# Moving the last batch's slot-table scatter from the attention block into the experts block, with the table operands held in outer memory and the shared-weight loads and splits reordered

A Trainium2 kernel in raw Bass, reviewed for correctness before it was run.

## The reference

~~~python
import numpy as np
import jax
import jax.numpy as jnp
def _softmax(x, axis=-1):
    return jax.nn.softmax(x, axis=axis)
def _gelu(x):
    return jax.nn.gelu(x, approximate=True)
def _silu(x):
    return jax.nn.silu(x)
def _sigmoid(x):
    return jax.nn.sigmoid(x)
def _layernorm(x, axis=-1, eps=1e-05):
    m = jnp.mean(x, axis=axis, keepdims=True)
    v = jnp.var(x, axis=axis, keepdims=True)
    return (x - m) / jnp.sqrt(v + eps)
def _scatter_add(tgt, idx, src, axis=0):
    return tgt.at[idx].add(src)
def _segment_sum(src, seg, n):
    return jax.ops.segment_sum(src, seg, n)
kernel_name = 'mk_decoder_postln_d1_seqx_r4_336016'
def setup_inputs(seed: int=0):
    np.random.seed(seed)
    _w = jnp.asarray
    def _rec_inputs():
        import jax
        import jax.numpy as jnp
        _rk = jax.random.key(seed)
        x = 7.22e-05 + 1 * jax.random.normal(jax.random.fold_in(_rk, 1), (16, 256, 512), jnp.float32)
        _lenS = 256 - jax.random.randint(jax.random.fold_in(_rk, 7), (16,), 0, max(1, 256 // 4) + 1, jnp.int32)
        _lenS2 = 256 - jax.random.randint(jax.random.fold_in(_rk, 8), (16,), 0, max(1, 256 // 4) + 1, jnp.int32)
        _ctx_512P = jax.random.normal(jax.random.fold_in(_rk, 11), (16, 16, 128), jnp.float32)
        _ctx_512c = jax.random.dirichlet(jax.random.fold_in(_rk, 511), 0.3 * jnp.ones((16,), jnp.float32), (16, 256))
        _ctx_512t = jnp.einsum('bsk,bkd->bsd', _ctx_512c, _ctx_512P)
        _ctx_512t = _ctx_512t * jax.lax.rsqrt(jnp.mean(jnp.square(_ctx_512t)) + 1e-12) * 0.953939
        ctx_512 = -0.000514642 + 1.00011 * (_ctx_512t + 0.3 * jax.random.normal(jax.random.fold_in(_rk, 611), (16, 256, 128), jnp.float32))
        return (x, ctx_512)
    x, ctx_512 = _rec_inputs()
    def _L0_attn_setup():
        import jax, jax.numpy as jnp
        import numpy as np
        E = 512
        H = 3
        key = jax.random.key(seed)
        ks = jax.random.split(key, 6)
        B, N = (4, 512)
        x = jax.random.normal(ks[0], (B, N, E), dtype=jnp.float32)
        Wq = jax.random.normal(ks[1], (H, E, E), dtype=jnp.float32) * 0.02
        Wk = jax.random.normal(ks[2], (H, E, E), dtype=jnp.float32) * 0.02
        Wv = jax.random.normal(ks[3], (H, E, E), dtype=jnp.float32) * 0.02
        fc_w = jax.random.normal(ks[4], (E, E), dtype=jnp.float32) * 0.02
        fc_b = jax.random.normal(ks[5], (E,), dtype=jnp.float32) * 0.02
        return {'x': x, 'Wq': Wq, 'Wk': Wk, 'Wv': Wv, 'fc_w': fc_w, 'fc_b': fc_b}
    _L0_attn_all = _L0_attn_setup()
    _L0_attn_in = {k: v for k, v in _L0_attn_all.items() if k in ('Wq', 'Wk', 'Wv', 'fc_w', 'fc_b')}
    del _L0_attn_all
    def _L0_xattn_setup():
        import jax, jax.numpy as jnp
        import numpy as np
        B, S, H, NH, L = (2, 512, 512, 16, 128)
        HD = H // NH
        key = jax.random.key(seed)
        k1, k2, k3, k4, k5 = jax.random.split(key, 5)
        scale = 0.02
        return {'q': jax.random.normal(k1, (B, S, H), dtype=jnp.float32), 'latent_kv': jax.random.normal(k2, (B, S, L), dtype=jnp.float32), 'Wq': jax.random.normal(k3, (H, H), dtype=jnp.float32) * scale, 'Wkv_expand': jax.random.normal(k4, (2 * H, L), dtype=jnp.float32) * scale, 'Wout': jax.random.normal(k5, (H, H), dtype=jnp.float32) * scale}
    _L0_xattn_all = _L0_xattn_setup()
    _L0_xattn_in = {k: v for k, v in _L0_xattn_all.items() if k in ('Wq', 'Wkv_expand', 'Wout')}
    del _L0_xattn_all
    def _L0_ffn_setup():
        import jax, jax.numpy as jnp
        import numpy as np
        H = 512
        F = 352
        E = 64
        TOP_K = 6
        CAP = 128
        SCALE = 1.0
        F_SH = 2 * F
        B, S = (1, 512)
        key = jax.random.key(seed)
        ks = jax.random.split(key, 8)
        s = 0.02
        return {'hidden_states': jax.random.normal(ks[0], (B, S, H), jnp.float32), 'gate_w': jax.random.normal(ks[1], (E, H), jnp.float32) * s, 'w_gate': jax.random.normal(ks[2], (E, H, F), jnp.float32) * s, 'w_up': jax.random.normal(ks[3], (E, H, F), jnp.float32) * s, 'w_down': jax.random.normal(ks[4], (E, F, H), jnp.float32) * s, 'sh_gate': jax.random.normal(ks[5], (F_SH, H), jnp.float32) * s, 'sh_up': jax.random.normal(ks[6], (F_SH, H), jnp.float32) * s, 'sh_down': jax.random.normal(ks[7], (H, F_SH), jnp.float32) * s}
    _L0_ffn_all = _L0_ffn_setup()
    _L0_ffn_in = {k: v for k, v in _L0_ffn_all.items() if k in ('gate_w', 'w_gate', 'w_up', 'w_down', 'sh_gate', 'sh_up', 'sh_down')}
    del _L0_ffn_all
    return {'x': x, 'ctx_512': ctx_512, 'L0_attn_Wq': _L0_attn_in['Wq'], 'L0_attn_Wk': _L0_attn_in['Wk'], 'L0_attn_Wv': _L0_attn_in['Wv'], 'L0_attn_fc_w': _L0_attn_in['fc_w'], 'L0_attn_fc_b': _L0_attn_in['fc_b'], 'L0_xattn_Wq': _L0_xattn_in['Wq'], 'L0_xattn_Wkv_expand': _L0_xattn_in['Wkv_expand'], 'L0_xattn_Wout': _L0_xattn_in['Wout'], 'L0_ffn_gate_w': _L0_ffn_in['gate_w'], 'L0_ffn_w_gate': _L0_ffn_in['w_gate'], 'L0_ffn_w_up': _L0_ffn_in['w_up'], 'L0_ffn_w_down': _L0_ffn_in['w_down'], 'L0_ffn_sh_gate': _L0_ffn_in['sh_gate'], 'L0_ffn_sh_up': _L0_ffn_in['sh_up'], 'L0_ffn_sh_down': _L0_ffn_in['sh_down']}
def reference(x, ctx_512, L0_attn_Wq, L0_attn_Wk, L0_attn_Wv, L0_attn_fc_w, L0_attn_fc_b, L0_xattn_Wq, L0_xattn_Wkv_expand, L0_xattn_Wout, L0_ffn_gate_w, L0_ffn_w_gate, L0_ffn_w_up, L0_ffn_w_down, L0_ffn_sh_gate, L0_ffn_sh_up, L0_ffn_sh_down):
    import jax
    import jax.numpy as jnp
    def _L0_attn_ref(x, Wq, Wk, Wv, fc_w, fc_b):
        import jax, jax.numpy as jnp
        import numpy as np
        E = 512
        H = 3
        Q = jnp.einsum('bne,hde->hbnd', x, Wq)
        K = jnp.einsum('bne,hde->hbnd', x, Wk)
        V = jnp.einsum('bne,hde->hbnd', x, Wv)
        scale = 1.0 / jnp.sqrt(jnp.float32(E))
        scores = jnp.einsum('hbnd,hbmd->hbnm', Q, K) * scale
        w = jax.nn.softmax(scores, axis=2)
        attn = jnp.einsum('hbnm,hbmd->hbnd', w, V)
        mean = jnp.mean(attn, axis=0)
        return mean @ fc_w.T + fc_b
    def _L0_xattn_ref(q, latent_kv, Wq, Wkv_expand, Wout):
        import jax, jax.numpy as jnp
        import numpy as np
        B, S, H, NH, L = (2, 512, 512, 16, 128)
        HD = H // NH
        b, sq, _ = q.shape
        sk = latent_kv.shape[1]
        qp = q @ Wq.T
        kv = latent_kv @ Wkv_expand.T
        k, v = jnp.split(kv, 2, axis=-1)
        qh = qp.reshape(b, sq, NH, HD).transpose(0, 2, 1, 3)
        kh = k.reshape(b, sk, NH, HD).transpose(0, 2, 1, 3)
        vh = v.reshape(b, sk, NH, HD).transpose(0, 2, 1, 3)
        inv_sqrt_d = 1.0 / jnp.sqrt(jnp.float32(HD))
        scores = jnp.einsum('bhqd,bhkd->bhqk', qh, kh) * inv_sqrt_d
        causal = jnp.tril(jnp.ones((sq, sk), dtype=bool))
        scores = jnp.where(causal, scores, jnp.finfo(scores.dtype).min)
        attn = jax.nn.softmax(scores, axis=-1)
        out = jnp.einsum('bhqk,bhkd->bhqd', attn, vh)
        out = out.transpose(0, 2, 1, 3).reshape(b, sq, H)
        return out @ Wout.T
    def _L0_ffn_ref(hidden_states, gate_w, w_gate, w_up, w_down, sh_gate, sh_up, sh_down):
        import jax, jax.numpy as jnp
        import numpy as np
        H = 512
        F = 352
        E = 64
        TOP_K = 6
        CAP = 128
        SCALE = 1.0
        F_SH = 2 * F
        B, S = (1, 512)
        b, s, _ = hidden_states.shape
        x = hidden_states.reshape(-1, H)
        T = x.shape[0]
        logits = x.astype(jnp.float32) @ gate_w.astype(jnp.float32).T
        scores = jax.nn.softmax(logits, axis=-1)
        topk_w, topk_idx = jax.lax.top_k(scores, TOP_K)
        topk_w = topk_w * SCALE
        eid = topk_idx.reshape(-1)
        x_exp = jnp.repeat(x, TOP_K, axis=0)
        order = jnp.argsort(eid)
        eid_s = eid[order]
        counts = jnp.bincount(eid, length=E)
        starts = jnp.cumsum(counts) - counts
        pos = jnp.arange(T * TOP_K) - starts[eid_s]
        valid = pos < CAP
        pos_c = jnp.where(valid, pos, CAP)
        buf = jnp.zeros((E, CAP + 1, H), x.dtype).at[eid_s, pos_c].set(x_exp[order])
        g = jax.nn.silu(jnp.einsum('ech,ehf->ecf', buf, w_gate))
        u = jnp.einsum('ech,ehf->ecf', buf, w_up)
        d = jnp.einsum('ecf,efh->ech', g * u, w_down)
        out_s = jnp.where(valid[:, None], d[eid_s, pos_c], 0.0)
        out_exp = jnp.zeros_like(out_s).at[order].set(out_s)
        y = jnp.einsum('tkh,tk->th', out_exp.reshape(T, TOP_K, H), topk_w)
        y = y.astype(x.dtype).reshape(b, s, H)
        gs = jax.nn.silu(hidden_states @ sh_gate.T)
        us = hidden_states @ sh_up.T
        y = y + gs * us @ sh_down.T
        return y
    x = _layernorm(x + _L0_attn_ref(x, L0_attn_Wq, L0_attn_Wk, L0_attn_Wv, L0_attn_fc_w, L0_attn_fc_b), axis=-1)
    x = _layernorm(x + _L0_xattn_ref(x, ctx_512, L0_xattn_Wq, L0_xattn_Wkv_expand, L0_xattn_Wout), axis=-1)
    x = _layernorm(x + _L0_ffn_ref(x, L0_ffn_gate_w, L0_ffn_w_gate, L0_ffn_w_up, L0_ffn_w_down, L0_ffn_sh_gate, L0_ffn_sh_up, L0_ffn_sh_down), axis=-1)
    return x
_drawn_inputs = setup_inputs
def setup_inputs(seed=0):
    import zlib
    import numpy as np
    out = dict(_drawn_inputs(seed))
    spreads = {}
    factors = {'L0_attn_Wq': 8.0,
     'L0_attn_Wk': 8.0,
     'L0_attn_Wv': 7.444,
     'L0_attn_fc_w': 7.383,
     'L0_attn_fc_b': 2.756,
     'L0_xattn_Wq': 8.0,
     'L0_ffn_gate_w': 8.0,
     'L0_ffn_w_gate': 8.0,
     'L0_ffn_w_up': 8.0,
     'L0_ffn_w_down': 8.0}
    for name, (base, spread) in spreads.items():
        noise = np.random.default_rng([zlib.crc32(name.encode()), seed]).standard_normal(out[name].shape)
        drawn = base * np.exp(spread * noise) if base else spread * noise
        out[name] = jnp.asarray(drawn.astype(out[name].dtype))
    for name, factor in factors.items():
        out[name] = (out[name] * factor).astype(out[name].dtype)
    return out
~~~

## The kernel before

This version passed the check below.

Parts that the change does not touch are left out, as marked.

~~~python
import math
from contextlib import ExitStack
import concourse.bass as bass
from concourse import mybir
F32 = mybir.dt.float32
F16 = mybir.dt.float16
U32 = mybir.dt.uint32
ALU = mybir.AluOpType
ACT = mybir.ActivationFunctionType
AX = mybir.AxisListType
P = 128
B, N, E = 16, 256, 512
T = B * N
H = 3
NH, HD, L = 16, 32, 128
NX, F, TOPK, CAP = 64, 352, 6, 128
FS = 2 * F
EC = E // P
NB = N // P
FC = 3
F_START = [0, P, F - P]
SC6 = 6
S_START = [0, P, 2 * P, 3 * P, 4 * P, FS - P]
EPS = 1e-5
W_SCALE = 64.0
SLOTS = NX * CAP
DUMMY = T
NO_SLOT = 16384.0
PASSES = [(0, 0), (0, 1), (1, 0)]
class Memory:
    def __init__(self, nc, stack):
        self.nc, self.stack = nc, stack
    def sb(self, name, shape, dt):
        return self.stack.enter_context(self.nc.sbuf_tensor(name, shape, dt))
    def ps(self, name, shape, dt):
        return self.stack.enter_context(self.nc.psum_tensor(name, shape, dt))
    def sem(self, name):
        return self.nc.alloc_semaphore(name)
class Loads:
    def __init__(self, m, wf, weights, stage, shared):
        self.wf, self.weights, self.stage, self.shared = wf, weights, stage, shared
        self.w_in = {(k, s): m.sem(f"{k}{s}_in") for k in wf for s in range(2)}
        self.shared_in = {k: m.sem(f"{k}_in") for k in ("SG", "SU", "SD")}
    def shared_half(self, sp, name):
        sp.dma_start(self.stage[name].rearrange("p (c n) -> p c n", c=EC),
                     self.shared[name].rearrange("(c p) n -> p c n", p=P)).then_inc(self.shared_in[name], 16)
    def projection(self, sp, name, e, s):
        sp.dma_start(self.wf[name][:, s, :],
                     self.weights[name][bass.ds(e, 1), :, :].rearrange("o (p c) f -> p (o c f)", c=EC))\
          .then_inc(self.w_in[name, s], 16)
    def down(self, sp, e, s):
        to, w_down = self.wf["WD"][:, s, :].rearrange("p (c n) -> p c n", c=FC), self.weights["WD"]
        sp.dma_start(to[:, 0:FC - 1, :],
                     w_down[bass.ds(e, 1), 0:(FC - 1) * P, :].rearrange("o (c p) n -> p (o c) n", p=P))\
          .then_inc(self.w_in["WD", s], 16)
        sp.dma_start(to[FC * P - F:P, FC - 1, :],
                     w_down[bass.ds(e, 1), (FC - 1) * P:F, :].rearrange("o p n -> p (o n)"))\
          .then_inc(self.w_in["WD", s], 16)
def own_wait(eng, taken):
    eng.sem_inc(taken, 1)
def inverse_root(dve, link, out, variance, tmp):
    v, bits, t = tmp[:, 0], tmp[:, 1], tmp[:, 2]
    link(dve.tensor_scalar(v, variance, EPS, None, ALU.add))
    link(dve.tensor_scalar(bits.bitcast(U32), v.bitcast(U32), 1, None, ALU.logical_shift_right))
    link(dve.tensor_scalar(out.bitcast(U32), bits.bitcast(U32), -1.0, float(0x5F3759DF), ALU.mult, ALU.add))
    for _ in range(3):
        link(dve.tensor_tensor(t, out, out, ALU.mult))
        link(dve.scalar_tensor_tensor(t, t, -0.5, v, ALU.mult, ALU.mult))
        link(dve.scalar_tensor_tensor(out, t, 1.5, out, ALU.add, ALU.mult))
def build(nc, x, xT, ctxT, wq, wk, wv, fcT, fcb, xwqT, wkvT, woutT, gateT, w_gate, w_up, w_down,
          sgT, suT, sdT, out):
    x2_d = nc.dram_tensor("x2_rows", (T + CAP, E), F32).ap()
    x2T_d = nc.dram_tensor("x2_transposed", (T // P, P, 2 * EC * P), F16).ap()
    table_d = nc.dram_tensor("slot_table", (SLOTS, 2), U32).ap()
    moe_d = nc.dram_tensor("expert_sums", (T + CAP, E), F32).ap()
    with ExitStack() as outer:
        m = Memory(nc, outer)
        ident = m.sb("ident", [P, P], F32)
        z = m.sb("x2_plus_shared", [P, T // P, E], F32)
        z_cols = z[:, :, :].rearrange("p t n -> p (t n)")
        stage, col = {}, T // P * E
        for name, cols in (("SU", EC * FS), ("SD", SC6 * E)):
            stage[name] = z_cols[:, col - cols:col]
            col -= cols
        AM = H * EC * E
        am = m.sb("attention_then_expert_weights", [P, 2 * AM], F32)
        wf, col = {}, 0
        for name, cols in (("WG", EC * F), ("WU", EC * F), ("WD", FC * E)):
            wf[name] = am[:, col:col + 2 * cols].rearrange("p (s n) -> p s n", s=2)
            col += 2 * cols
        stage["SG"] = am[:, col:col + EC * FS]
        stage["rest"] = am[:, col + EC * FS:2 * AM]
        loads = Loads(m, wf, dict(WG=w_gate, WU=w_up, WD=w_down), stage, dict(SG=sgT, SU=suT))
        with ExitStack() as s:
            mem = Memory(nc, s)
            w = dict(
                A=am[:, 0:AM].bitcast(F16).rearrange("p (a h c n) -> p a h c n", a=2, h=H, c=EC),
                M=am[:, AM:2 * AM].bitcast(F16).rearrange("p (a h c n) -> p a h c n", a=2, h=H, c=EC),
                xwq=mem.sb("xwq_split", [P, 2, EC, E], F16),
                wkv=mem.sb("wkv_split", [P, 2, 2 * E], F16),
                wout=mem.sb("wout_split", [P, 2, EC, E], F16),
                gate=mem.sb("gate_split", [P, 2, EC, NX], F16),
# ... lines 103 to 109 left out
                token=mem.sb("token_numbers", [P, NB], F32),
                empty=mem.sb("empty_slots", [P, NX, 2], U32),
                zeros=mem.sb("zero_rows", [P, 2 * E], F32),
                xT_in=mem.sb("xT_in", [P, EC, N], F32),
                xs=mem.sb("xT_split", [P, 2, EC, N], F16),
                xT_loaded=mem.sem("xT_loaded"), xT_split=mem.sem("xT_split_done"), xfer=mem.sem("pool_high_half"),
            )
            with ExitStack() as t:
                prepare(nc, Memory(nc, t), ident, w, z_cols, xT, wq, wk, wv, fcT, fcb, xwqT, wkvT, woutT, gateT)
            with ExitStack() as t:
                attend(nc, Memory(nc, t), ident, w, z_cols, x, xT, ctxT, x2_d, x2T_d, table_d, moe_d,
                       loads)
        with ExitStack() as s:
            experts(nc, Memory(nc, s), ident, z, loads, x2_d, x2T_d, table_d, moe_d, sdT)
        with ExitStack() as s:
            finish(nc, Memory(nc, s), moe_d, z, out)
def prepare(nc, mem, ident, w, z_cols, xT, wq, wk, wv, fcT, fcb, xwqT, wkvT, woutT, gateT):
    NSTAGE = 4
    stage = z_cols[:, 0:NSTAGE * EC * E].rearrange("p (k n) -> p k n", k=NSTAGE)
    empty_id = mem.sb("empty_ids", [P, NX], F32)
    qs = mem.sb("wq_split", [P, 2, H, EC, E], F16)
    ks = mem.sb("wk_split", [P, 2, H, EC, E], F16)
    at_col = NSTAGE * EC * E
# ... lines 133 to 163 left out
    with nc.Block() as block:
# ... lines 165 to 176 left out
        def _(pool):
            step = mem.sem("pool_const_step")
            done = [0]
            def then_wait(ins):
                ins.then_inc(step, 1)
                done[0] += 1
                pool.wait_ge(step, done[0])
            then_wait(pool.memset(ident[:, :], 0.0))
            pool.affine_select(out=ident[:, :], in_=ident[:, :], compare_op=ALU.not_equal, fill=1.0,
                               base=0, pattern=[[-1, P]], channel_multiplier=1).then_inc(const, 1)
# ... lines 187 to 218 left out
        def _(act):
            def split(n):
                act.wait_ge(staged[n % NSTAGE], 16 * (n // NSTAGE + 1))
                src, dst = at(n)
                act.activation(dst(0), src, ACT.Copy, scale=W_SCALE).then_inc(high, 1)
            n = 0
            for j, (kind, h, c) in enumerate(folds):
# ... lines 226 to 273 left out
BODY = [
# ... lines 275 to 285 left out
A_STEPS = {"Y", "V", "S", "S1", "S2", "O"}
X_READER = [s for s in BODY if s[0] in ("Y", "V", "S")][-1]
C_STEPS = {"TX", "R", "RC", "RM", "CT", "RS"}
RING_STEPS = {"Y", "V", "S", "O", "T", "Q", "K", "C", "MT", "AV", "OUT", "TX", "R", "CT"}
SPLIT_STEPS = {"Y", "V", "T", "Q", "K", "C", "TX"}
RING = 4
RING_A, RING_B, RING_C = 20, 16, 4
LINKS_A, LINKS_B, LINKS_C, LINKS_LN = 6, 4, 12, 14
def done_before(i, per_a, per_b=0, per_c=0):
    if isinstance(i, int):
        return per_a * min(i, B) + per_b * min(max(i - 1, 0), B) + per_c * min(max(i - 2, 0), B)
    return i * (per_a + per_b + per_c) - (per_b + 2 * per_c)
def attend(nc, mem, ident, w, spare, x, xT, ctxT, x2_d, x2T_d, table_d, moe_d, loads):
    x_in = mem.sb("x_in", [P, NB, E], F32)
    xT_in, xs = w["xT_in"], w["xs"]
    xT_loaded, xT_split, xfer = w["xT_loaded"], w["xT_split"], w["xfer"]
    c_in = mem.sb("ctx_in", [P, N], F32)
    xb = mem.sb("x_plus_bias", [P, NB, E], F32)
    cs = mem.sb("ctx_split", [P, 2, N], F16)
    e32 = mem.sb("exp_scores", [P, NB, N], F32)
    ws = mem.sb("weights_split", [P, 2, H, NB, N], F16)
    srow = mem.sb("score_rows", [P, NB, 4], F32)
# ... lines 308 to 320 left out
    def spare_cols(n):
        at_col[0] += n
        return spare[:, at_col[0] - n:at_col[0]]
    p32 = spare_cols(2 * 4 * (N + P)).rearrange("p (s r n) -> p s r n", s=2, r=4)
    ps = spare_cols(2 * 4 * (N + P)).bitcast(F16).rearrange("p (s a r n) -> p s a r n", s=2, a=2, r=4)
    v = spare[:, T // P * E - H * NB * E:T // P * E].bitcast(F16).rearrange("p (a h t n) -> p a h t n", a=2, h=H, t=NB)
    os_ = spare_cols(EC * N).bitcast(F16).rearrange("p (a c n) -> p a c n", a=2, c=EC)
    x2s = spare_cols(NB * EC * P).bitcast(F16).rearrange("p (t a c n) -> p t a c n", t=NB, a=2, c=EC)
    hot = spare_cols(NB * TOPK * NX).rearrange("p (t k n) -> p t k n", t=NB, k=TOPK)
    hit = spare_cols(NB * TOPK * NX).rearrange("p (t k n) -> p t k n", t=NB, k=TOPK)
    y = spare_cols(EC * N).bitcast(F16).rearrange("p (a c n) -> p a c n", a=2, c=EC)
    pre2 = spare_cols(NB * E).rearrange("p (t n) -> p t n", t=NB)
# ... lines 333 to 337 left out
    top = mem.sb("top8", [P, NB, 8], F32)
    topi = mem.sb("top8_index", [P, NB, 8], U32)
    topf = mem.sb("top8_index_float", [P, NB, 8], F32)
    etop = mem.sb("exp_top8", [P, NB, 8], F32)
    rrow = mem.sb("router_rows", [P, NB, 4], F32)
    chosen = mem.sb("chosen", [P, NB, NX], F16)
    total = mem.sb("chosen_before", [P, NX], F16)
    over = mem.sb("over_capacity", [P, NB, NX], F32)
    slot = mem.sb("slots", [P, NB, NX], F32)
    slotk = mem.sb("slot_of_choice", [P, NB, TOPK], F32)
    sloti = mem.sb("slot_of_choice_int", [P, NB, TOPK], U32)
    rec = mem.sb("table_records", [P, NB, TOPK, 2], U32)
    bank = [mem.ps(f"ring{n}", [P, 512], F32) for n in range(RING)]
    quad = mem.ps("quad", [P, 4, 512], F32)
    ctx_loaded, x_loaded = mem.sem("ctx_loaded"), mem.sem("x_loaded")
    ctx_split_, xb_ready = mem.sem("ctx_split_done"), mem.sem("xb_ready")
    full = mem.sem("ring_full")
    high = mem.sem("ring_high_half")
    free = mem.sem("ring_free")
    smax = mem.sem("score_max")
    sexp = mem.sem("score_exp")
# ... lines 359 to 364 left out
    pmask = mem.sem("causal_masked")
    phigh = mem.sem("p_high_half")
    pready = mem.sem("p_ready")
    ohigh = mem.sem("cross_out_high")
    oready = mem.sem("cross_out_ready")
    x2_stored, x2T_stored = mem.sem("x2_stored"), mem.sem("x2T_stored")
    filled, slots_empty = mem.sem("dram_filled"), mem.sem("slots_empty")
    rmax, rexp = mem.sem("router_max"), mem.sem("router_exp")
    chosen_ready = mem.sem("chosen_ready")
    rec_ready = mem.sem("records_ready")
    scattered = mem.sem("records_scattered")
    rec_used = mem.sem("records_used")
    dve_step = mem.sem("dve_step")
    taken = mem.sem("waits_taken")
    FULL = lambda steps: {s: n for n, s in enumerate(x for x in steps if x[0] in RING_STEPS)}
    SPLIT = lambda steps: {s: n for n, s in enumerate(x for x in steps if x[0] in SPLIT_STEPS)}
    class Body:
        def __init__(self, i):
            self.i = i
            self.a = not (isinstance(i, int) and i >= B)
            self.b = not (isinstance(i, int) and not 1 <= i <= B)
            self.c = not (isinstance(i, int) and i < 2)
            self.steps = [s for s in BODY if
                          (self.a if s[0] in A_STEPS else self.c if s[0] in C_STEPS else
                           self.a or self.b if s[0] == "LN" else self.b)]
            self.ring, self.split = FULL(self.steps), SPLIT(self.steps)
        def is_(self, i):
            return isinstance(self.i, int) and self.i == i
        def job(self, *step):
            return done_before(self.i, RING_A, RING_B, RING_C) + (self.ring[step] + 1)
        def last_job(self, *step):
            steps = [s for s in BODY if s in FULL(BODY) and (s[0] in A_STEPS or not self.is_(1))]
            after = len(steps) - 1 - steps.index(step)
            return done_before(self.i, RING_A, RING_B, RING_C) - after
# ... lines 399 to 417 left out
    with nc.Block() as block:
        @block.sync
        def _(sp):
            def fills():
# ... lines 422 to 428 left out
                for d in (moe_d, x2_d):
                    sp.dma_start(d[T:T + CAP, :], w["zeros"][:, 0:E]).then_inc(filled, 16)
                    n += 1
                return n
            filling = [0]
            def emit(b):
                i = b.i
                if b.a and not b.is_(0):
                    sp.wait_ge(xT_split, b.n(1, 0, 0, 0))
                    sp.dma_start(xT_in[:, :, :], xT_d[:, :, bass.ds(i * N, N)]).then_inc(xT_loaded, 16)
                if b.b:
                    if not b.is_(1):
                        sp.wait_ge(ctx_split_, b.n(0, 1, 0, 0))
                    sp.dma_start(c_in[:, :], ctxT[:, bass.ds((i - 1) * N, N)]).then_inc(ctx_loaded, 16)
                if b.a:
                    if not b.is_(0):
                        sp.wait_ge(xb_ready, b.n(1, 0, 0, 0))
                    sp.dma_start(x_in[:, :, :], x_d[:, bass.ds(i * NB, NB), :]).then_inc(x_loaded, 16)
                if b.c:
                    sp.wait_ge(ln2, b.n(0, 0, 1, 1))
# ... lines 449 to 472 left out
        def _(pool):
            def emit(b):
                if b.a and not b.is_(0):
                    pool.wait_ge(xT_loaded, b.n(16, 0, 0, 16))
                    pool.wait_ge(full, b.last_job(*X_READER))
                    own_wait(pool, taken)
                    pool.tensor_copy(xs[:, 0, :, :], xT_in[:, :, :]).then_inc(xfer, 1)
                    pool.wait_ge(xfer, b.n(1, 1, 0, 1))
                    pool.tensor_tensor(xs[:, 1, :, :], xT_in[:, :, :], xs[:, 0, :, :], ALU.subtract)\
                        .then_inc(xT_split, 1)
                if b.b:
                    pool.wait_ge(ctx_loaded, b.n(0, 16, 0, 16))
                    if not b.is_(1):
                        pool.wait_ge(full, b.last_job("C", 1, 0))
                    own_wait(pool, taken)
                    pool.tensor_copy(cs[:, 0, :], c_in[:, :]).then_inc(xfer, 1)
                    pool.wait_ge(xfer, b.n(1, 1, 0, 2 if b.a else 1))
                    pool.tensor_tensor(cs[:, 1, :], c_in[:, :], cs[:, 0, :], ALU.subtract)\
                        .then_inc(ctx_split_, 1)
                if b.a:
                    pool.wait_ge(x_loaded, b.n(16, 0, 0, 16))
                    if not b.is_(0):
                        pool.wait_ge(ln1, b.n(1, 0, 0, 0))
                    for t in range(NB):
                        last = pool.tensor_tensor(xb[:, t, :], x_in[:, t, :], w["bias"][:, :], ALU.add)
                    last.then_inc(xb_ready, 1)
                def scatter(first, end):
                    if first == 0:
                        pool.wait_ge(rec_ready, b.n(0, 0, 1, 1))
                        own_wait(pool, taken)
                    for tb, c in [(tb, c) for tb in range(NB) for c in range(TOPK)][first:end]:
                        pool.indirect_dma_start(
                            table_d, bass.IndirectOffsetOnAxis(ap=sloti[:, tb, c:c + 1], axis=0),
                            rec[:, tb, c, :], None, bounds_check=SLOTS - 1, oob_is_err=False)\
                            .then_inc(scattered, 16)
                if b.b:
                    for g in range(EC):
                        pool.wait_ge(pexp, b.n(0, 4, 0, g + 1))
                        own_wait(pool, taken)
                        pool.affine_select(
                            out=p32[:, g % 2, :, 0:2 * P], in_=p32[:, g % 2, :, 0:2 * P],
                            compare_op=ALU.is_ge, fill=0.0, base=0, pattern=[[0, 4], [0, 2], [1, P]],
                            channel_multiplier=-1).then_inc(pmask, 1)
                        if b.c and g > 0:
                            scatter((g - 1) * NB * TOPK // (EC - 1), g * NB * TOPK // (EC - 1))
                elif b.c:
                    scatter(0, NB * TOPK)
                if b.is_(0):
                    pool.wait_ge(slots_empty, 16)
                    pool.sem_inc(rec_used, 1)
                if b.c:
                    pool.wait_ge(scattered, 16 * NB * TOPK * b.n(0, 0, 1, 1))
                    pool.sem_inc(rec_used, 1)
            bodies(pool, emit)
            pool.wait_ge(scattered, 16 * NB * TOPK * B)
        @block.tensor
        def _(pe):
            def product(out_, left, right, chunks, inc=None):
                n = 0
                for c in range(chunks):
                    for a, b in PASSES:
                        last = pe.matmul(out_, left(a, c), right(b, c), start=(n == 0),
                                         stop=(n == 3 * chunks - 1))
                        n += 1
                return last
            def emit(b):
                for s in b.steps:
# ... lines 540 to 543 left out
                    if name == "Y":
                        if h == 0 and g == 0:
                            pe.wait_ge(xT_split, b.n(1, 0, 0, 1))
                        for l in range(2):
# ... lines 548 to 683 left out
        SC = 1.0 / math.sqrt(E)
# ... lines 685 to 728 left out
        def _(dve):
# ... lines 730 to 733 left out
            def emit(b):
# ... lines 735 to 739 left out
                def norm(parts):
# ... lines 741 to 743 left out
                    link(last)
                    own_wait(dve, taken)
                    for n, _, _ in rows:
                        last = dve.bn_aggr(mv[:, n, :], stats[:, n, :])
# ... lines 748 to 754 left out
                for s in b.steps:
# ... lines 756 to 799 left out
                    elif name == "M":
                        dve.wait_ge(quad_full, b.n(0, 8, 0, g + 1))
                        own_wait(dve, taken)
                        for qb, lo, n in ((0, 0, P), (1, P, N)):
                            for r in range(4):
# ... lines 805 to 829 left out
                    elif name == "R":
# ... lines 831 to 833 left out
                        dve.wait_ge(free, b.job(*s))
                        own_wait(dve, taken)
                        for t in range(NB):
                            last = dve.max(top[:, t, :], lg[:, t, :])
# ... lines 838 to 875 left out
                    elif name == "RS":
                        dve.wait_ge(free, b.job("CT", 0, 0))
                        link(dve.tensor_tensor(slot[:, :, :], slot[:, :, :], over[:, :, :], ALU.add))
                        for t in range(NB):
                            last = dve.tensor_tensor(hit[:, t, :, :], hot[:, t, :, :],
                                                     slot[:, t, :].unsqueeze(1).to_broadcast([P, TOPK, NX]),
                                                     ALU.mult)
                        link(last)
                        link(dve.tensor_reduce(slotk[:, :, :], hit[:, :, :, :], axis=AX.X, op=ALU.add))
                        dve.tensor_copy(sloti[:, :, :], slotk[:, :, :]).then_inc(rec_ready, 1)
                assert links[0] == LINKS_A * b.a + LINKS_B * b.b + LINKS_C * b.c + LINKS_LN * (b.a or b.b)
            bodies(dve, emit)
MOE = [
    ("WG", 0), ("WU", 0), ("SG", 0), ("SU", 0), ("WG", 1), ("SG", 1), ("X", 0), ("SU", 1), ("WU", 1),
    ("X", 1), ("G", 0), ("SHT", 0), ("SHT", 1), ("U", 0), ("WD", 0), ("G", 1), ("HT", 0), ("U", 1),
    ("D", 0), ("HT", 1), ("WD", 1), ("SD", 0), ("D", 1),
]
MOE_JOBS = {s: n for n, s in enumerate(x for x in MOE if not x[0].startswith("W"))}
MOE_BANK = [n % 8 for n in range(16)] + [6]
MOE_SPLITS = [s for s in MOE if s[0] in ("X", "HT", "SHT")]
MOE_GATES = [s for s in MOE if s[0] in ("G", "SG")]
MOE_UPS = [s for s in MOE if s[0] in ("U", "SU")]
MOE_WEIGHTS = [s for s in MOE if s[0].startswith("W")]
MOE_FREED = [s for u in MOE if not u[0].startswith("W") and u not in MOE_GATES
             for s in ([(u[0].replace("U", "G"), u[1]), u] if u in MOE_UPS else [u])]
def experts(nc, mem, ident, z, loads, x2_d, x2T_d, table_d, moe_d, sdT):
    BODIES = T // P
    NJ = len(MOE_JOBS)
    HALF = FS // 2
    assert NX == 2 * BODIES and HALF <= 512 and len(MOE_BANK) == NJ
    shared = dict(SG=mem.sb("shared_gate", [P, 2, EC, FS], F16), SU=mem.sb("shared_up", [P, 2, EC, FS], F16),
                  SD=mem.sb("shared_down", [P, 2, SC6, E], F16))
    wf, w_in, shared_stage, shared_in = loads.wf, loads.w_in, loads.stage, loads.shared_in
    wh = dict(WG=mem.sb("w_gate_split", [P, 2, 2, EC * F], F16), WU=mem.sb("w_up_split", [P, 2, 2, EC * F], F16),
              WD=mem.sb("w_down_split", [P, 2, 2, FC * E], F16))
    records = mem.sb("records", [P, NX, 2], U32)
    gi = mem.sb("gather_index", [P, 2, 1], U32)
    si = mem.sb("scatter_index", [P, 2, 1], U32)
    xg = mem.sb("gathered", [P, 2, E], F32)
    xgs = mem.sb("gathered_T_split", [P, 2, 2, EC, P], F16)
# ... lines 916 to 919 left out
    hs = mem.sb("hidden_T_split", [P, 2, 2, FC, P], F16)
    ssilu32 = mem.sb("shared_silu", [P, FS], F32)
    sh32 = shared_stage["rest"][:, 0:FS]
    shs = mem.sb("shared_hidden_T_split", [P, 2, SC6, P], F16)
    d32 = shared_stage["SG"][:, 0:2 * E].rearrange("p (s n) -> p s n", s=2)
    banks = [mem.ps(f"moe_bank{n}", [P, 512], F32) for n in range(8)]
    shared_high, shared_low = mem.sem("shared_high"), mem.sem("shared_low")
# ... lines 927 to 936 left out
    added = mem.sem("expert_added")
    taken = mem.sem("waits_taken_3")
    def count(order, i, step):
        return i * len(order) + (order.index(step) + 1)
# ... lines 941 to 951 left out
        elif not first:
            eng.wait_ge(free, i * NJ + (MOE_FREED.index(users[-1]) + 1 - NJ))
    def bodies(eng, emit):
        emit(0, True)
        with eng.Fori(1, BODIES) as i:
            emit(i, False)
    with nc.Block() as block:
        @block.sync
        def _(sp):
            sp.dma_start(records[:, :, :], table_d.rearrange("(e p) c -> p e c", p=CAP)).then_inc(records_in, 16)
            def emit(i, first):
                if first:
                    dst = shared_stage["SD"].rearrange("p (c n) -> p c n", c=SC6)
                    whole, own = (SC6 - 1) * P, FS - (SC6 - 1) * P
                    sp.dma_start(dst[:, 0:SC6 - 1, :], sdT[0:whole, :].rearrange("(c p) n -> p c n", p=P))\
                      .then_inc(shared_in["SD"], 16)
                    sp.dma_start(dst[P - own:P, SC6 - 1, :], sdT[whole:FS, :]).then_inc(shared_in["SD"], 16)
                for s in range(2):
                    if not first:
                        for k in ("WG", "WU"):
                            sp.wait_ge(w_low, count(MOE_WEIGHTS, i - 1, (k, s)))
                            loads.projection(sp, k, 2 * i + s, s)
                    if s == 0:
                        if not first:
                            sp.wait_ge(full, job(i - 1, "SU", 1))
                        sp.dma_start(x2t[:, :, :, :].rearrange("p a c n -> p (a c n)"),
                                     x2T_d[bass.ds(i, 1), :, :].rearrange("o p n -> p (o n)")).then_inc(x2t_in, 16)
                    if not first:
                        sp.wait_ge(w_low, count(MOE_WEIGHTS, i - 1, ("WD", s)))
                        loads.down(sp, 2 * i + s, s)
                if not first:
                    sp.wait_ge(free, freed(i - 1, "SD", 0))
                sp.dma_start(x2n[:, :], x2_d[bass.ds(i * P, P), :]).then_inc(x2n_in, 16)
            bodies(sp, emit)
        @block.gpsimd
        def _(pool):
            def gather(i, first):
                for s in range(2):
                    if not first:
                        pool.wait_ge(gathered[s], 16 * i)
                        pool.wait_ge(full, job(i - 1, "X", s))
                        own_wait(pool, taken)
                    pool.tensor_copy(gi[:, s, :], records[:, bass.ds(2 * i + s, 1), 0]).then_inc(index_ready, 1)
                    pool.wait_ge(index_ready, (4 * i - 2 if not first else 0) + (s + 1))
                    own_wait(pool, taken)
                    pool.indirect_dma_start(xg[:, s, :], None, x2_d,
                                            bass.IndirectOffsetOnAxis(ap=gi[:, s, :], axis=0),
                                            bounds_check=T + CAP - 1).then_inc(gathered[s], 16)
            def add(i, first, gathers_after):
                for s in range(2):
                    pool.wait_ge(free, freed(i, "D", s))
                    if not (first and s == 0):
                        pool.wait_ge(added, 32 * i + 16 * s)
                    own_wait(pool, taken)
                    pool.tensor_copy(si[:, s, :], records[:, bass.ds(2 * i + s, 1), 0]).then_inc(index_ready, 1)
                    pool.wait_ge(index_ready, 4 * i + (2 + gathers_after + s + 1))
                    own_wait(pool, taken)
                    pool.indirect_dma_start(moe_d, bass.IndirectOffsetOnAxis(ap=si[:, s, :], axis=0),
                                            d32[:, s, :], None, bounds_check=T + CAP - 1,
                                            compute_op=ALU.add).then_inc(added, 16)
            pool.wait_ge(records_in, 16)
            gather(0, True)
            gather(1, False)
            add(0, True, 2)
            with pool.Fori(2, BODIES) as i:
                gather(i, False)
                add(i - 1, False, 2)
            add(BODIES - 1, False, 0)
            pool.wait_ge(added, 32 * BODIES)
        @block.tensor
        def _(pe):
# ... lines 1023 to 1030 left out
            def emit(i, first):
                for step in MOE:
# ... lines 1033 to 1049 left out
                    elif name in ("SG", "SU"):
                        if s == 0 and name == "SG":
                            pe.wait_ge(x2t_in, 16 * i + 16)
                        if first:
                            pe.wait_ge(shared_low, 1 if name == "SG" else 2)
                        last = product(o[:, 0:HALF], lambda a, c: x2t[:, a, c, :],
                                       lambda b, c: shared[name][:, b, c, s * HALF:(s + 1) * HALF], EC)
# ... lines 1057 to 1061 left out
                    elif name == "SHT":
                        pe.wait_ge(prod, count(MOE_UPS, i, ("SU", 1)))
                        for f in range(FC):
                            f0 = S_START[FC * s + f]
                            last = pe.transpose(o[:, f * P:(f + 1) * P], sh32[:, f0:f0 + P], ident[:, :])
                    elif name == "D":
                        pe.wait_ge(w_low, count(MOE_WEIGHTS, i, ("WD", s)))
                        pe.wait_ge(free, freed(i, "HT", s))
                        last = product(o[:, :], lambda a, f: hs[:, s, a, f, :],
                                       lambda b, f: wh["WD"][:, s, b, f * E:(f + 1) * E], FC)
                    elif name == "SD":
# ... lines 1073 to 1075 left out
                        last = product(o[:, :], lambda a, f: shs[:, a, f, :],
                                       lambda b, f: shared["SD"][:, b, f, :], SC6)
                    last.then_inc(full, 1)
            bodies(pe, emit)
# ... lines 1080 to 1089 left out
        def _(act):
            def split_shared(name):
                act.activation(shared[name][:, 0, :, :].rearrange("p c n -> p (c n)"),
                               shared_stage[name], ACT.Copy, scale=W_SCALE).then_inc(shared_high, 1)
            act.wait_ge(shared_in["SG"], 16)
            split_shared("SG")
            def emit(i, first):
                for step in MOE:
                    name, s = step
                    if first and step == ("WD", 0):
                        act.wait_ge(shared_in["SD"], 32)
                        act.wait_ge(zero_rows, 1)
                        split_shared("SD")
                    if first and step == ("SU", 0):
                        act.wait_ge(shared_in["SU"], 16)
                        split_shared("SU")
                    if step in MOE_SPLITS:
                        act.wait_ge(full, job(i, *step))
                        cols, half = halves(step)
                        act.activation(half(0), bank_of(step)[:, 0:cols], ACT.Copy).then_inc(high, 1)
                    elif name in wf:
                        act.wait_ge(w_in[name, s], (16 * i + 16) * (2 if name == "WD" else 1))
                        if not first:
                            act.wait_ge(full, job(i - 1, name[1], s))
                        act.activation(wh[name][:, s, 0, :], wf[name][:, s, :], ACT.Copy, scale=W_SCALE)\
                           .then_inc(w_high, 1)
                    elif step in MOE_GATES:
                        act.wait_ge(full, job(i, *step))
                        if not first:
                            act.wait_ge(prod, count(MOE_UPS, i - 1, ("U" if name == "G" else "SU", s)))
                        act.activation(silu_of(name, s), bank_of(step)[:, 0:F if name == "G" else HALF],
                                       ACT.Silu, scale=1.0 / W_SCALE).then_inc(silu, 1)
            bodies(act, emit)
        @block.vector
        def _(dve):
            dve.memset(shared_stage["SD"][0:SC6 * P - FS, (SC6 - 1) * E:SC6 * E], 0.0)
            for s in range(2):
                last = dve.memset(wf["WD"][0:FC * P - F, s, (FC - 1) * E:FC * E], 0.0)
            last.then_inc(zero_rows, 1)
            def split_shared(n, name):
                dve.wait_ge(shared_high, n + 1)
                dve.scalar_tensor_tensor(shared[name][:, 1, :, :].rearrange("p c n -> p (c n)"),
                                         shared_stage[name], W_SCALE,
                                         shared[name][:, 0, :, :].rearrange("p c n -> p (c n)"),
                                         ALU.mult, ALU.subtract).then_inc(shared_low, 1)
            split_shared(0, "SG")
            dve.wait_ge(records_in, 16)
            def emit(i, first):
                for step in MOE:
                    name, s = step
                    if first and step == ("SU", 0):
                        split_shared(1, "SU")
                    if first and step == ("WD", 0):
                        split_shared(2, "SD")
                    if first and name == "SD":
                        dve.wait_ge(shared_low, 3)
                    if step in MOE_SPLITS:
                        dve.wait_ge(high, count(MOE_SPLITS, i, step))
                        cols, half = halves(step)
                        dve.tensor_tensor(half(1), bank_of(step)[:, 0:cols], half(0), ALU.subtract)\
                           .then_inc(free, 1)
                    elif name in wf:
# ... lines 1152 to 1154 left out
                    elif step in MOE_UPS:
                        dve.wait_ge(full, job(i, *step))
                        dve.wait_ge(silu, count(MOE_GATES, i, ("G" if name == "U" else "SG", s)))
                        dst = h32[:, s, :] if name == "U" else sh32[:, s * HALF:(s + 1) * HALF]
                        dve.scalar_tensor_tensor(dst, bank_of(step)[:, 0:F if name == "U" else HALF],
                                                 1.0 / W_SCALE, silu_of(name, s), ALU.mult, ALU.mult)\
                           .then_inc(prod, 1)
# ... lines 1162 to 1177 left out
def finish(nc, mem, moe_d, z, out):
    R = 4
    TILES = T // (P * R)
# ... lines 1181 to 1193 left out
    with nc.Block() as block:
        @block.sync
        def _(sp):
            for n in range(TILES):
                if n >= 2:
                    sp.wait_ge(summed, n - 1)
                sp.dma_start(a[:, n % 2], rows(moe_d, n)).then_inc(loaded[n % 2], 16)
        @block.vector
        def _(dve):
# ... lines 1203 to 1239 left out
def kernel(x, ctx_512, L0_attn_Wq, L0_attn_Wk, L0_attn_Wv, L0_attn_fc_w, L0_attn_fc_b, L0_xattn_Wq,
# ... lines 1241 to 1259 left out
    args = [nc.dram_tensor(f"in_{k}", a.shape, mybir.dt.from_np(a.dtype), kind="ExternalInput").ap()
            for k, a in arrays.items()]
    out = nc.dram_tensor("out_rows_dram", (T, E), F32, kind="ExternalOutput").ap()
# ... lines 1263 to 1266 left out
~~~

## The change

The change lets the expert phase start before the routing records of the last batch have been scattered. The indices, records and two semaphores of the scatter move into a `Table` object allocated in outer memory. GpSimd issues the last batch's scatter at the head of the experts block, and SyncE reads the slot table back only after all scatters have landed. The shared-expert load of `sdT` now stands ahead of the `records` load, and the splits of `SU` and `SD` move to earlier steps, where ScalarE's halves can fill the time the records need.

~~~diff
--- before.py
+++ after.py
@@ -55,8 +55,21 @@
           .then_inc(self.w_in["WD", s], 16)
         sp.dma_start(to[FC * P - F:P, FC - 1, :],
                      w_down[bass.ds(e, 1), (FC - 1) * P:F, :].rearrange("o p n -> p (o n)"))\
           .then_inc(self.w_in["WD", s], 16)
+class Table:
+    def __init__(self, m, table_d):
+        self.dram = table_d
+        self.slot = m.sb("slot_of_choice", [P, NB, TOPK], U32)
+        self.record = m.sb("table_records", [P, NB, TOPK, 2], U32)
+        self.ready = m.sem("records_ready")
+        self.scattered = m.sem("records_scattered")
+    def scatter(self, pool, first, end):
+        for tb, c in [(tb, c) for tb in range(NB) for c in range(TOPK)][first:end]:
+            pool.indirect_dma_start(
+                self.dram, bass.IndirectOffsetOnAxis(ap=self.slot[:, tb, c:c + 1], axis=0),
+                self.record[:, tb, c, :], None, bounds_check=SLOTS - 1, oob_is_err=False)\
+                .then_inc(self.scattered, 16)
 def own_wait(eng, taken):
     eng.sem_inc(taken, 1)
 def inverse_root(dve, link, out, variance, tmp):
     v, bits, t = tmp[:, 0], tmp[:, 1], tmp[:, 2]
@@ -89,8 +102,9 @@
             wf[name] = am[:, col:col + 2 * cols].rearrange("p (s n) -> p s n", s=2)
             col += 2 * cols
         stage["SG"] = am[:, col:col + EC * FS]
         stage["rest"] = am[:, col + EC * FS:2 * AM]
+        table = Table(m, table_d)
         loads = Loads(m, wf, dict(WG=w_gate, WU=w_up, WD=w_down), stage, dict(SG=sgT, SU=suT))
         with ExitStack() as s:
             mem = Memory(nc, s)
             w = dict(
@@ -117,11 +131,11 @@
             with ExitStack() as t:
                 prepare(nc, Memory(nc, t), ident, w, z_cols, xT, wq, wk, wv, fcT, fcb, xwqT, wkvT, woutT, gateT)
             with ExitStack() as t:
                 attend(nc, Memory(nc, t), ident, w, z_cols, x, xT, ctxT, x2_d, x2T_d, table_d, moe_d,
-                       loads)
+                       loads, table)
         with ExitStack() as s:
-            experts(nc, Memory(nc, s), ident, z, loads, x2_d, x2T_d, table_d, moe_d, sdT)
+            experts(nc, Memory(nc, s), ident, z, loads, table, x2_d, x2T_d, table_d, moe_d, sdT)
         with ExitStack() as s:
             finish(nc, Memory(nc, s), moe_d, z, out)
 def prepare(nc, mem, ident, w, z_cols, xT, wq, wk, wv, fcT, fcb, xwqT, wkvT, woutT, gateT):
     NSTAGE = 4
@@ -294,9 +308,9 @@
 def done_before(i, per_a, per_b=0, per_c=0):
     if isinstance(i, int):
         return per_a * min(i, B) + per_b * min(max(i - 1, 0), B) + per_c * min(max(i - 2, 0), B)
     return i * (per_a + per_b + per_c) - (per_b + 2 * per_c)
-def attend(nc, mem, ident, w, spare, x, xT, ctxT, x2_d, x2T_d, table_d, moe_d, loads):
+def attend(nc, mem, ident, w, spare, x, xT, ctxT, x2_d, x2T_d, table_d, moe_d, loads, table):
     x_in = mem.sb("x_in", [P, NB, E], F32)
     xT_in, xs = w["xT_in"], w["xs"]
     xT_loaded, xT_split, xfer = w["xT_loaded"], w["xT_split"], w["xfer"]
     c_in = mem.sb("ctx_in", [P, N], F32)
@@ -343,11 +357,10 @@
     chosen = mem.sb("chosen", [P, NB, NX], F16)
     total = mem.sb("chosen_before", [P, NX], F16)
     over = mem.sb("over_capacity", [P, NB, NX], F32)
     slot = mem.sb("slots", [P, NB, NX], F32)
-    slotk = mem.sb("slot_of_choice", [P, NB, TOPK], F32)
-    sloti = mem.sb("slot_of_choice_int", [P, NB, TOPK], U32)
-    rec = mem.sb("table_records", [P, NB, TOPK, 2], U32)
+    slotk = mem.sb("slot_of_choice_float", [P, NB, TOPK], F32)
+    sloti, rec, rec_ready, scattered = table.slot, table.record, table.ready, table.scattered
     bank = [mem.ps(f"ring{n}", [P, 512], F32) for n in range(RING)]
     quad = mem.ps("quad", [P, 4, 512], F32)
     ctx_loaded, x_loaded = mem.sem("ctx_loaded"), mem.sem("x_loaded")
     ctx_split_, xb_ready = mem.sem("ctx_split_done"), mem.sem("xb_ready")
@@ -370,10 +383,8 @@
     x2_stored, x2T_stored = mem.sem("x2_stored"), mem.sem("x2T_stored")
     filled, slots_empty = mem.sem("dram_filled"), mem.sem("slots_empty")
     rmax, rexp = mem.sem("router_max"), mem.sem("router_exp")
     chosen_ready = mem.sem("chosen_ready")
-    rec_ready = mem.sem("records_ready")
-    scattered = mem.sem("records_scattered")
     rec_used = mem.sem("records_used")
     dve_step = mem.sem("dve_step")
     taken = mem.sem("waits_taken")
     FULL = lambda steps: {s: n for n, s in enumerate(x for x in steps if x[0] in RING_STEPS)}
@@ -495,37 +506,28 @@
                         pool.wait_ge(ln1, b.n(1, 0, 0, 0))
                     for t in range(NB):
                         last = pool.tensor_tensor(xb[:, t, :], x_in[:, t, :], w["bias"][:, :], ALU.add)
                     last.then_inc(xb_ready, 1)
-                def scatter(first, end):
-                    if first == 0:
-                        pool.wait_ge(rec_ready, b.n(0, 0, 1, 1))
-                        own_wait(pool, taken)
-                    for tb, c in [(tb, c) for tb in range(NB) for c in range(TOPK)][first:end]:
-                        pool.indirect_dma_start(
-                            table_d, bass.IndirectOffsetOnAxis(ap=sloti[:, tb, c:c + 1], axis=0),
-                            rec[:, tb, c, :], None, bounds_check=SLOTS - 1, oob_is_err=False)\
-                            .then_inc(scattered, 16)
                 if b.b:
                     for g in range(EC):
                         pool.wait_ge(pexp, b.n(0, 4, 0, g + 1))
                         own_wait(pool, taken)
                         pool.affine_select(
                             out=p32[:, g % 2, :, 0:2 * P], in_=p32[:, g % 2, :, 0:2 * P],
                             compare_op=ALU.is_ge, fill=0.0, base=0, pattern=[[0, 4], [0, 2], [1, P]],
                             channel_multiplier=-1).then_inc(pmask, 1)
+                        if b.c and g == 1:
+                            pool.wait_ge(rec_ready, b.n(0, 0, 1, 1))
+                            own_wait(pool, taken)
                         if b.c and g > 0:
-                            scatter((g - 1) * NB * TOPK // (EC - 1), g * NB * TOPK // (EC - 1))
-                elif b.c:
-                    scatter(0, NB * TOPK)
+                            table.scatter(pool, (g - 1) * NB * TOPK // (EC - 1), g * NB * TOPK // (EC - 1))
                 if b.is_(0):
                     pool.wait_ge(slots_empty, 16)
                     pool.sem_inc(rec_used, 1)
-                if b.c:
+                if b.c and b.b:
                     pool.wait_ge(scattered, 16 * NB * TOPK * b.n(0, 0, 1, 1))
                     pool.sem_inc(rec_used, 1)
             bodies(pool, emit)
-            pool.wait_ge(scattered, 16 * NB * TOPK * B)
         @block.tensor
         def _(pe):
             def product(out_, left, right, chunks, inc=None):
                 n = 0
@@ -897,9 +899,9 @@
 MOE_UPS = [s for s in MOE if s[0] in ("U", "SU")]
 MOE_WEIGHTS = [s for s in MOE if s[0].startswith("W")]
 MOE_FREED = [s for u in MOE if not u[0].startswith("W") and u not in MOE_GATES
              for s in ([(u[0].replace("U", "G"), u[1]), u] if u in MOE_UPS else [u])]
-def experts(nc, mem, ident, z, loads, x2_d, x2T_d, table_d, moe_d, sdT):
+def experts(nc, mem, ident, z, loads, table, x2_d, x2T_d, table_d, moe_d, sdT):
     BODIES = T // P
     NJ = len(MOE_JOBS)
     HALF = FS // 2
     assert NX == 2 * BODIES and HALF <= 512 and len(MOE_BANK) == NJ
@@ -957,16 +959,9 @@
             emit(i, False)
     with nc.Block() as block:
         @block.sync
         def _(sp):
-            sp.dma_start(records[:, :, :], table_d.rearrange("(e p) c -> p e c", p=CAP)).then_inc(records_in, 16)
             def emit(i, first):
-                if first:
-                    dst = shared_stage["SD"].rearrange("p (c n) -> p c n", c=SC6)
-                    whole, own = (SC6 - 1) * P, FS - (SC6 - 1) * P
-                    sp.dma_start(dst[:, 0:SC6 - 1, :], sdT[0:whole, :].rearrange("(c p) n -> p c n", p=P))\
-                      .then_inc(shared_in["SD"], 16)
-                    sp.dma_start(dst[P - own:P, SC6 - 1, :], sdT[whole:FS, :]).then_inc(shared_in["SD"], 16)
                 for s in range(2):
                     if not first:
                         for k in ("WG", "WU"):
                             sp.wait_ge(w_low, count(MOE_WEIGHTS, i - 1, (k, s)))
@@ -975,14 +970,24 @@
                         if not first:
                             sp.wait_ge(full, job(i - 1, "SU", 1))
                         sp.dma_start(x2t[:, :, :, :].rearrange("p a c n -> p (a c n)"),
                                      x2T_d[bass.ds(i, 1), :, :].rearrange("o p n -> p (o n)")).then_inc(x2t_in, 16)
+                    if first and s == 0:
+                        dst = shared_stage["SD"].rearrange("p (c n) -> p c n", c=SC6)
+                        whole, own = (SC6 - 1) * P, FS - (SC6 - 1) * P
+                        sp.dma_start(dst[:, 0:SC6 - 1, :], sdT[0:whole, :].rearrange("(c p) n -> p c n", p=P))\
+                          .then_inc(shared_in["SD"], 16)
+                        sp.dma_start(dst[P - own:P, SC6 - 1, :], sdT[whole:FS, :]).then_inc(shared_in["SD"], 16)
                     if not first:
                         sp.wait_ge(w_low, count(MOE_WEIGHTS, i - 1, ("WD", s)))
                         loads.down(sp, 2 * i + s, s)
                 if not first:
                     sp.wait_ge(free, freed(i - 1, "SD", 0))
                 sp.dma_start(x2n[:, :], x2_d[bass.ds(i * P, P), :]).then_inc(x2n_in, 16)
+                if first:
+                    sp.wait_ge(table.scattered, 16 * NB * TOPK * B)
+                    sp.dma_start(records[:, :, :], table_d.rearrange("(e p) c -> p e c", p=CAP))\
+                      .then_inc(records_in, 16)
             bodies(sp, emit)
         @block.gpsimd
         def _(pool):
             def gather(i, first):
@@ -1008,8 +1013,10 @@
                     own_wait(pool, taken)
                     pool.indirect_dma_start(moe_d, bass.IndirectOffsetOnAxis(ap=si[:, s, :], axis=0),
                                             d32[:, s, :], None, bounds_check=T + CAP - 1,
                                             compute_op=ALU.add).then_inc(added, 16)
+            pool.wait_ge(table.ready, B)
+            table.scatter(pool, 0, NB * TOPK)
             pool.wait_ge(records_in, 16)
             gather(0, True)
             gather(1, False)
             add(0, True, 2)
@@ -1095,13 +1102,13 @@
             split_shared("SG")
             def emit(i, first):
                 for step in MOE:
                     name, s = step
-                    if first and step == ("WD", 0):
+                    if first and step == ("SG", 1):
                         act.wait_ge(shared_in["SD"], 32)
                         act.wait_ge(zero_rows, 1)
                         split_shared("SD")
-                    if first and step == ("SU", 0):
+                    if first and step == ("SG", 0):
                         act.wait_ge(shared_in["SU"], 16)
                         split_shared("SU")
                     if step in MOE_SPLITS:
                         act.wait_ge(full, job(i, *step))
@@ -1136,11 +1143,11 @@
             dve.wait_ge(records_in, 16)
             def emit(i, first):
                 for step in MOE:
                     name, s = step
-                    if first and step == ("SU", 0):
+                    if first and step == ("SG", 0):
                         split_shared(1, "SU")
-                    if first and step == ("WD", 0):
+                    if first and step == ("SG", 1):
                         split_shared(2, "SD")
                     if first and name == "SD":
                         dve.wait_ge(shared_low, 3)
                     if step in MOE_SPLITS:
~~~

## The check

The check is the build for the chip, then a run in the instruction-level simulator with its race detector on. The run must end, and the outputs must be finite and agree with the reference within bounds. The ways it can end:

A. it passes
B. a data race: two accesses to the same memory (SBUF, PSUM or DRAM) that nothing orders, a PSUM bank conflict among them
C. a semaphore race: a wait that different increments can meet, or an increment or clear that is not ordered with a wait and can change what the wait sees
D. deadlock or hang: instructions wait on each other for ever, whether the build finds the cycle, the simulator stops, or the run times out
E. NaN or inf turns up in an output or on the way
F. wrong values: finite, but they differ from the reference by more than the check allows
G. a read of memory that was never written or still holds another tile's data, or an access out of bounds
H. the build refuses the kernel: no space, an operand or instruction that the hardware rules do not allow, or a check of the builder such as low-precision accumulation
I. the chip stops the program with an error

## The review, before the run

**Lifetime of the scatter operands.** `sloti` and `rec` were in `attend`'s memory, which `experts` allocates again. They now come from `table = Table(m, table_d)` on the outer stack, so the late DMAs read live bytes. The old name `slot_of_choice` is freed by renaming `slotk` to `slot_of_choice_float`, so no name is used twice.

**Counts in `attend`.** Bodies run 0 to 17, and `b.c` holds for 2 to 17. Only body 17 has `b.c` without `b.b`.
- Bodies 2 to 16 scatter batches 0 to 14 in three groups of four. Each then waits for `16 * NB * TOPK * b.n(0, 0, 1, 1)`, so 192 × 15 = 2880 has landed when the block ends.
- `rec_used` gets one increment in body 0 and 15 from bodies 2 to 16, which makes 16. VectorE's wait for batch 15 is in omitted lines. By the pattern of `b.n(0, 0, 1, 1)` it needs 15 + 1 = 16. The dropped 17th increment would have served only a batch 16, which does not exist.
- `rec_ready` reaches 16 from the 16 `RS` steps, and `pool.wait_ge(table.ready, B)` asks for 16.

**Reading the table.** SyncE runs `sp.wait_ge(table.scattered, 16 * NB * TOPK * B)`, which is 3072 and equals 2880 + 12 × 16. Only the full sum meets it, so no subset of the DMAs in flight can release it. The `records` DMA follows, and GpSimd and VectorE still wait for `records_in`. Twelve scatters in flight together are not new, since the old body 17 issued `scatter(0, NB * TOPK)`.

**Deadlock.**
- SyncE's first body has no wait before the `scattered` one. GpSimd's scatter needs only `table.ready`, so `records_in` arrives.
- ScalarE at `("SG", 0)` waits for `shared_in["SU"]`, loaded from `attend`, then splits. VectorE at the same step gets `shared_high` 2 and gives `shared_low` 2, before PE's `SU` 0 needs it.
- ScalarE at `("SG", 1)` needs `shared_in["SD"]` 32 and `zero_rows`. Before that step, beyond loads issued in `attend`, it needs only `full` for `SG` 0, which needs `shared_low` 1 and `x2t_in`. VectorE's earlier `SU` 0 job needs `shared_low` 2 and the `SG` 0 silu, both available. There is no cycle.
- ScalarE and VectorE still split in the order SG, SU, SD, so `shared_high` and `shared_low` keep their meaning.

**Staging memory.** SU staging is columns 13568 to 16383 of `z`, and SD staging is 10496 to 13567. The first body's `z` tile is columns 0 to 511, and no tile reaches 10496 before body 20. The `sdT` tail goes to partitions 64 to 127 and the memset covers 0 to 63. `d32` overlays SG staging but is written at `D`, after both SG splits.

**Space.** The outer tensors plus `experts` come to about 212,288 bytes per partition, taking the four omitted allocation lines as `x2t`, `x2n`, `silu32` and `h32`. The new tensors add 48 + 96 bytes. The Trainium skill's SBUF page gives about 208 KiB usable, or 212,992 bytes. That leaves roughly 500 bytes, before alignment and any builder constants. In `attend` the change is neutral, and `prepare` appears to have kilobytes to spare.

**Waits in front of instructions.** Every earlier indirect DMA that follows a wait has `own_wait` between the two. The new one, `pool.wait_ge(table.ready, B)`, goes straight into `table.scatter`. The loop code shares `own_wait` with values that depend on the trip. Constant waits already stand directly before `affine_select` in `prepare` and before the first `tensor_copy` in `gather(0, True)`. This wait is constant too, and its ordering is sound either way.

**Numerics and layout.** Indices, records, bounds check and splits are unchanged.

The places that deserve least trust are the narrow SBUF margin and the indirect DMA directly behind a wait. Both would show in the build.

Chances: A 0.85, B 0.04, C 0.02, D 0.02, E 0.005, F 0.015, G 0.01, H 0.035, I 0.005.

Forecast: A

## The result

The version passed the check.

## Which parts matter

Each of these was run through the same check:

- the change without its part at lines 499 to 523 (from `def scatter(first, end):`) of the kernel before: passed the check
- the change without its part at lines 979 to 1012 (from `if not first:`) of the kernel before: deadlocked ("DeadlockException: Deadlock detected! / simulate(): machine quiescent with 41 timeline(s) still parked — deadlock: /   core 0 I-5196: parked on SemWait { wait: SyncWait { sync_type: semaphore, id: 160, ant_name: Some("records_in"), wait_mode: sem_ge_imm, wait_value: Some(16), wait_reg: None }, receive_overhead_ns: 35 }")

## Why

The scatter of batch 15 leaves `attend` and runs at the head of `experts`. It holds because its operands, its counts and the read of the table move together.

**Operands.** `table = Table(m, table_d)` allocates `slot` and `record` on the outer stack, and the semaphores `ready` and `scattered` with `alloc_semaphore`. `attend` uses them under its old names: `sloti, rec, rec_ready, scattered = table.slot, table.record, table.ready, table.scattered`. Had the two tensors stayed in `attend`'s memory, `experts` could have placed its own tensors over them before the DMAs read them (not run).

**Counts in `attend`.** Counted from `Body`, the bodies that scatter here have both `b.b` and `b.c`, which is 2 to 16. Each adds 12 × 16 = 192, so `scattered` is 2880 after 15 batches. The condition `if b.c and b.b:` keeps body 17 away from its wait for 3072. With the old `if b.c:` and the scatter gone from that body, GpSimd would have waited in `attend` for a scatter that stands later in its own stream (not run).

**Read of the table.** GpSimd's stream in `experts` is `pool.wait_ge(table.ready, B)`, then `table.scatter(pool, 0, NB * TOPK)`, then `pool.wait_ge(records_in, 16)`. SyncE's is the loads of `x2t`, `sdT` and `x2n`, none behind a wait in the first body. Then come `sp.wait_ge(table.scattered, 16 * NB * TOPK * B)` and the `records` load. The scatter stands before GpSimd's wait and needs nothing from SyncE, so there is no cycle. The wait asks for 3072 = 2880 + 192, which only all twelve completions give. With `B - 1` in that wait, 2880 would already satisfy it and the table could be read without batch 15 (not run).

**The run that deadlocked.** It leaves out the part at 979 to 1012, which holds the new `sdT` loads, the new `records` load and the scatter. The removal of the old `records` load stayed in force. No instruction was left that increments `records_in`, so the wait "parked on SemWait" for 16 lacks a producer, and there is no cycle. `shared_in["SD"]` lost its loads as well. The message shows that the `records` load must exist; the run does not test the place or order of the moved loads.

**The run that passed.** It leaves out the part at 499 to 523, so `attend` again scatters batch 15 and waits for 3072. `experts` then scatters the same batch again, and SyncE's wait for 3072 is already met. By the code, the `records` load and the second scatter are not ordered in that variant. They write and read the same table, but the second scatter uses the same indices and records, so any row it writes gets the same values. The check passed. Thus a pass does not by itself show that this DRAM pair is ordered. In the full change the value 3072 shows it.

**Splits.** ScalarE and VectorE both moved the `SU` split to `("SG", 0)` and the `SD` split to `("SG", 1)`. The order SG, SU, SD is unchanged, so `shared_high` and `shared_low` keep their meanings. Moving one engine's pair past a step that waits on the other could have blocked both (not run).

**Not settled.** VectorE's wait on `rec_used` and the body of `bodies` in `attend` are in omitted lines. No run says why the detector was silent in the variant that passed. No run measures whether the move saves time.

## On a chip

The pass leaves open whether the table read follows the last scatter on silicon, because a variant that leaves those two unordered passed as well. The argument for the chip rests on the code's wait for 3072 and on the Trainium skill's page on DMA, which says data has landed only once the full completion count has arrived.

## The review in hindsight

The forecast of A was right. The deciding step was the count "3072 and equals 2880 + 12 × 16. Only the full sum meets it", together with placing body 17 as the only one with `b.c` and without `b.b`. The deadlock section also placed the scatter before the wait on `records_in`, so no cycle remained.

The review gave the two least trusted places as the SBUF margin and the indirect DMA directly behind a wait. The build accepted both. The margin of roughly 500 bytes rested on a guess at omitted allocations, which the review stated, and the pass does not confirm that figure.

No real flaw shows in the reasoning for the letter. The review could not know that the variant with a doubled scatter would pass, but it rested the ordering on the count and not on the detector, which is what that run calls for.

## What to carry to other kernels

When work moves from one block to a later one, move its operands, its semaphores and every wait on its total together, and recount each total by block. Check that the block left behind no longer waits for increments that now come later, and that some instruction still produces each awaited count. Prove the order of DRAM writes and reads from the semaphore values, since a variant whose code leaves such a pair unordered passed this check.
